# A change to a kernel

A Trainium2 kernel in Tile. Each change is traced through the code before it is run; then its result is given, and at the end why.

## The inputs

From the reference program:

~~~python
kernel_name = 'mk_recurrent_d1_jaxref_r2_9a3359'
_drawn_inputs = setup_inputs
def setup_inputs(seed: int=0):
    np.random.seed(seed)
    _w = jnp.asarray
    def _L0_attn_setup():
        import jax, jax.numpy as jnp
        import numpy as np
        D_MODEL = 512
        N_HEADS = 16
        D_K = D_MODEL // N_HEADS
        WINDOW = 256
        NEG_INF = -1e+30
        key = jax.random.key(seed)
        ks = jax.random.split(key, 9)
        d = D_MODEL
        scale = 0.02
        return {'x': jax.random.normal(ks[0], (1, 1024, d), dtype=jnp.float32), 'Wq': jax.random.normal(ks[1], (d, d), dtype=jnp.float32) * scale, 'bq': jax.random.normal(ks[2], (d,), dtype=jnp.float32) * scale, 'Wk': jax.random.normal(ks[3], (d, d), dtype=jnp.float32) * scale, 'bk': jax.random.normal(ks[4], (d,), dtype=jnp.float32) * scale, 'Wv': jax.random.normal(ks[5], (d, d), dtype=jnp.float32) * scale, 'bv': jax.random.normal(ks[6], (d,), dtype=jnp.float32) * scale, 'Wo': jax.random.normal(ks[7], (d, d), dtype=jnp.float32) * scale, 'bo': jax.random.normal(ks[8], (d,), dtype=jnp.float32) * scale}
    _L0_attn_in = _L0_attn_setup()
    def _L0_ffn_setup():
        import jax, jax.numpy as jnp
        import numpy as np
        MAX_VAL = 100.0
        key = jax.random.key(seed)
        k1, k2, k3 = jax.random.split(key, 3)
        B, S, D_IN, D_OUT = (4, 4096, 512, 512)
        x = jax.random.normal(k1, (B, S, D_IN), dtype=jnp.float32)
        weights = jax.random.normal(k2, (D_OUT, D_IN), dtype=jnp.float32)
        scale = jnp.ones((D_OUT,), dtype=jnp.float32)
        bias = jax.random.normal(k3, (D_OUT,), dtype=jnp.float32)
        return {'x': x, 'weights': weights, 'scale': scale, 'bias': bias}
    _L0_ffn_in = _L0_ffn_setup()
    _d = {'L0_attn_x': _L0_attn_in['x'], 'L0_attn_Wq': _L0_attn_in['Wq'], 'L0_attn_bq': _L0_attn_in['bq'], 'L0_attn_Wk': _L0_attn_in['Wk'], 'L0_attn_bk': _L0_attn_in['bk'], 'L0_attn_Wv': _L0_attn_in['Wv'], 'L0_attn_bv': _L0_attn_in['bv'], 'L0_attn_Wo': _L0_attn_in['Wo'], 'L0_attn_bo': _L0_attn_in['bo'], 'L0_ffn_weights': _L0_ffn_in['weights'], 'L0_ffn_scale': _L0_ffn_in['scale'], 'L0_ffn_bias': _L0_ffn_in['bias']}
    _x0 = _d['L0_attn_x']
    _d['L0_attn_x'] = jax.random.normal(jax.random.fold_in(jax.random.key(seed), 1), (8, 1024, 512), dtype=_x0.dtype)
    del _x0
    return _d
def setup_inputs(seed=0):
    import zlib
    import numpy as np
    out = dict(_drawn_inputs(seed))
    spreads = {'L0_ffn_scale': (1.0, 0.2)}
    factors = {'L0_attn_bq': 22.212, 'L0_attn_bk': 64.0, 'L0_ffn_bias': 3.253}
    for name, (base, spread) in spreads.items():
        noise = np.random.default_rng([zlib.crc32(name.encode()), seed]).standard_normal(out[name].shape)
        drawn = base * np.exp(spread * noise) if base else spread * noise
        out[name] = jnp.asarray(drawn.astype(out[name].dtype))
    for name, factor in factors.items():
        out[name] = (out[name] * factor).astype(out[name].dtype)
    return out
~~~

## The kernel

This version passes the check below. Parts that the changes do not touch are left out, as marked.

~~~python
import math
from contextlib import ExitStack
import concourse.bass as bass
import concourse.tile as tile
from concourse import mybir
from concourse.masks import make_identity
from concourse._compat import with_exitstack
F32 = mybir.dt.float32
F32R = mybir.dt.float32r
BF16 = mybir.dt.bfloat16
AF = mybir.ActivationFunctionType
ALU = mybir.AluOpType
AX = mybir.AxisListType
P = 128
B = 8
L = 1024
D = 512
H = 16
DK = D // H
WINDOW = 256
NT = L // P
NC = D // P
NH = P // DK
HALF = 512
# ... lines 25 to 57 left out
LAST = {1: 6, 0: 8}
TOTAL = {1: 0, 0: 7}
@with_exitstack
def tile_gated_window_attention(
    ctx: ExitStack,
    tc: tile.TileContext,
    x: bass.AP,
    wq: bass.AP,
    bq: bass.AP,
    wk: bass.AP,
    bk: bass.AP,
    wv: bass.AP,
    bv: bass.AP,
    wo: bass.AP,
    bo: bass.AP,
    fw: bass.AP,
    fscale: bass.AP,
    fbias: bass.AP,
    out: bass.AP,
):
    nc = tc.nc
    PSUM = bass.MemoryType.PSUM
    def pool(name, bufs, **kw):
        return ctx.enter_context(tc.tile_pool(name=name, bufs=bufs, **kw))
    const = pool("const", 1)
    xpool = pool("xpool", 5)
    xres = pool("xres", 3)
# ... lines 85 to 98 stand in the diff
    ctx.enter_context(tc.manual_schedule())
    def head_rows(h):
        return slice(h * DK, (h + 1) * DK)
    def bank(name, dtype=F32, n=512):
        return ps_t.tile([P, n], dtype, tag="bank", name=name)
    def temp(name):
        return tmp.tile([P, D], F32, tag="tmp", name=name)
    def tokens(a, b, it):
        return a[b].rearrange("(w m) d -> m w d", w=NW)[it * MT : (it + 1) * MT]
    xt = {}
    def load_x(b, it):
        where, tag = (vpool, "v") if (b, it // 4) == (0, 1) else (xpool, "x")
        t = where.tile([P, D], F32, tag=tag, name=f"x_{b}_{it}")
        nc.sync.dma_start(t, tokens(x, b, it))
        xt[b, it] = t
    staged = {}
    def fetch_weight(name, src, tiles, queue):
        staged[name] = [t[:, o, :] for t in tiles for o in range(t.shape[1])]
        n = D // len(tiles)
        for i, t in enumerate(tiles):
            queue.dma_start(t, src[i * n : (i + 1) * n, :].rearrange("(o p) d -> p o d", p=P))
    def chunks(where, tag, name):
        t = where.tile([P, NC, D], F32, tag=tag, name=name)
        return [t[:, 0:2, :], t[:, 2:4, :]]
    for it in range(4):
# ... lines 124 to 130 left out
    for it in range(4, NT):
# ... lines 132 to 135 left out
    rows = {}
# ... lines 137 to 139 left out
        rows[name] = t
    fetch_weight(
        "wo", wo,
        [heads.tile([P, 1, D], F32, tag="a0", name=f"wo_st_{o}") for o in range(NC)], nc.sync,
    )
    ident = const.tile([P, P], F32, name="ident")
# ... lines 146 to 153 left out
    after = const.tile([P, P], BF16, name="after")
# ... lines 155 to 173 left out
    class Work:
        def __init__(
            self, cost, run, split=None, edge=False, late=False, ready=None, turn=False,
            opens=False, closes=False, slow=False,
        ):
            self.cost, self.run, self.split = cost, run, split
            self.edge, self.late, self.turn = edge or turn, late, turn
            self.opens, self.closes, self.slow = opens, closes, closes and slow
            self.ready = ready or (lambda: True)
            self.early = False
    wT = {}
    copies = [0]
    def evacuate(dst, src):
        copies[0] += 1
        if copies[0] % 2:
            nc.vector.tensor_copy(dst, src)
        else:
            nc.scalar.copy(dst, src)
    def turn_weight(name):
        def turn(c):
            if c == 0:
                wT[name] = const.tile(
                    [P, NC, D], F32R if name == "fw" else F32, name=f"{name}T"
                )
            dst = wT[name]
            if name == "wk" and c % 2:
                ps = ps_a.tile([P, 512], F32, tag="av", name=f"wkT_{c}")
            else:
                ps = bank(f"{name}T_{c}")
            for o in range(NC):
                nc.tensor.transpose(
                    ps[:, o * P : (o + 1) * P], staged[name][o][:, c * P : (c + 1) * P], ident
                )
            if name == "fw":
# ... lines 208 to 220 stand in the diff
        mv, rstd, shift_by = {}, {}, {}
        def stats(i, it):
            if i == 0:
                mv[0] = small.tile([P, 4, 2], F32, tag="mv", name=f"mv_{b}_{half}")
            st = small.tile([P, 6], F32, tag="st", name=f"st_{b}_{it}")
            nc.vector.bn_stats(st, xt[b, it])
            nc.vector.bn_aggr(mv[0][:, i, :], st)
        def scale(lo=0, hi=4):
            if lo == 0:
                rstd[0] = small.tile([P, 4], F32, tag="rstd", name=f"rstd_{b}_{half}")
            r = rstd[0][:, lo:hi]
            nc.gpsimd.tensor_scalar(r, mv[0][:, lo:hi, 1], EPS, None, ALU.add)
# ... lines 233 to 235 left out
            shift_by[0] = small.tile([P, 4], F32, tag="nmr", name=f"nmr_{b}_{half}")
            scaled.add((b, half))
            nc.gpsimd.tensor_tensor(shift_by[0], mv[0][:, :, 0], rstd[0], ALU.mult)
            nc.gpsimd.tensor_scalar(shift_by[0], shift_by[0], -1.0, None, ALU.mult)
        def normalise(i, it):
            x = xt[b, it]
            normed.add((b, it))
            if b == 0:
                nc.vector.tensor_scalar(
                    x, x, mv[0][:, i, 0:1], rstd[0][:, i : i + 1], ALU.subtract, ALU.mult
# ... lines 246 to 250 left out
        def turn(i, it):
            if (b, half) not in xnT:
                xnT[b, half] = seq.tile([P, NC, HALF], F32, tag="xnT", name=f"xnT_{b}_{half}")
            turned.add((b, it))
            ps = bank(f"xnT_ps_{b}_{it}")
            x = xt.pop((b, it))
            normed.discard((b, it))
            for c in range(NC):
                nc.tensor.transpose(ps[:, c * P : (c + 1) * P], x[:, c * P : (c + 1) * P], ident)
            nc.scalar.copy(
                xnT[b, half][:, :, i * P : (i + 1) * P], ps.rearrange("p (c t) -> p c t", c=NC)
            )
# ... lines 263 to 268 left out
    def xn_cols(b, it):
        return xnT[b, it // 4][:, :, (it % 4) * P : (it % 4 + 1) * P]
    vt, qt, kt, gd = {}, {}, {}, {}
    def product(name, pairs, cost, after, ready=None, slow=False):
        hold = []
        n = len(pairs)
        def chunk(i, lo=0, hi=512):
            if i == 0 and lo == 0:
                hold.append(bank(name))
            lhsT, rhs = pairs[i]()
            for q in range(NH):
                cols = head_rows(q)
                nc.tensor.matmul(
                    hold[0][cols, lo:hi], lhsT=lhsT[:, cols], rhs=rhs[:, lo:hi],
                    start=(i == 0 and lo == 0), stop=(i == n - 1), skip_group_check=True,
                )
            if i == n - 1 and hi == 512:
                after(hold[0])
        def work(i):
            def piece(lo, hi, split=None):
                return Work(
                    (hi - lo) / 512 * cost, lambda: chunk(i, lo, hi), split, ready=ready,
                    opens=i == 0 and lo == 0, closes=i == n - 1 and hi == 512, slow=slow,
                )
            def split(part):
                at = min(max(64 * math.ceil(part / cost * 8 - 0.3), 192), 320)
# ... lines 295 to 311 stand in the diff
            if (b, g) not in into:
                into[b, g] = qk.tile([P, L], F32, tag=which, name=f"{which}_{b}_{g}")
            nc.scalar.activation(
                into[b, g][:, half * HALF : (half + 1) * HALF], ps, AF.Identity,
                bias=bias[:, g : g + 1], scale=1.0,
            )
        return product(
            f"{which}_ps_{b}_{g}_{half}",
            [
                (lambda c=c: (wT[w][:, c, g * P : (g + 1) * P], xnT[b, half][:, c, :]))
                for c in range(NC)
            ],
            0.86,
# ... lines 325 to 336 stand in the diff
            y[0] = temp(f"y_{b}_{it}")
            nc.vector.tensor_tensor(ps, ps, rows["fscale"], ALU.mult)
            nc.vector.tensor_tensor(y[0], ps, rows["fbias"], ALU.add)
            nc.gpsimd.tensor_scalar(y[0], y[0], MAX_VAL, -MAX_VAL, ALU.min, ALU.max)
        def squash():
            t[0] = temp(f"t_{b}_{it}")
            nc.scalar.activation(t[0], y[0], AF.Tanh, scale=0.5)
        def finish():
            nc.vector.scalar_tensor_tensor(t[0], t[0], 1.0, y[0], ALU.add, ALU.mult)
            if b not in gd:
                gd[b] = spill.tile([NT, P, D], F32, tag="g", name=f"g_{b}")
            nc.sync.dma_start(gd[b][it], t[0])
        squash = Work(0, squash, ready=lambda: 0 in y)
        finish = Work(0, finish, ready=lambda: 0 in t)
        hold = []
        def passes(i):
            if i == 0:
                hold.append(bank(f"y_ps_{b}_{it}"))
            for c in range(NC):
                nc.tensor.matmul(
                    hold[0], lhsT=part[i][:, c, :], rhs=wT["fw"][:, c, :],
# ... lines 358 to 363 stand in the diff
            passes(1)
        if plain:
            main = product(
                f"y_ps_{b}_{it}",
                [(lambda c=c: (xn_cols(b, it)[:, c, :], wT["fw"].bitcast(F32)[:, c, :]))
                 for c in range(NC)],
                0.86,
                after,
                slow=True,
            )
            return None, main, squash, finish
        halves = [
            Work(1.0, lambda: passes(0), edge=True, ready=lambda: bool(part), opens=True),
            Work(1.0, lambda: passes(1), ready=lambda: bool(hold), closes=True, slow=True),
        ]
        main = Work(
# ... lines 380 to 386 stand in the diff
    pm = const.tile([P, 2, NT, NH], F32, name="pm")
    nc.gpsimd.memset(pm, LOWEST)
    shift = {}
    def quad(name):
        return ps_q.tile([P, NH, 512], F32, tag="quad", name=name)
    def maxima_quad(b, g, n):
        sc = quad(f"s_{b}_{g}_{n}")
        at, fresh = 0, False
        for i, lo, hi in S_QUADS[n]:
            w = hi - lo
            if lo <= i * P < hi:
                for h in range(NH):
                    nc.tensor.matmul(
                        sc[:, h, at + w - P : at + w],
                        lhsT=place_of[head_rows(h), :],
                        rhs=after[head_rows(h), :],
                        start=not fresh,
                        stop=False,
                        skip_group_check=True,
                    )
                fresh = True
            at += w
        at = 0
        for i, lo, hi in S_QUADS[n]:
            w = hi - lo
            for h in range(NH):
                nc.tensor.matmul(
# ... lines 414 to 418 left out
                    skip_group_check=True,
# ... lines 420 to 422 left out
        at = 0
# ... lines 424 to 429 left out
    def shift_parts(half):
        its = slice(half * 4, half * 4 + 4)
        m = small.tile([P, 4, NH, 4], F32, tag="m", name="m", bufs=2)
        part = mt.rearrange("p i (h r) -> p i h r", h=NH)[:, its]
        both = pm.rearrange("p c i h -> p i h c")[:, its]
        def reduce(out, of, op=ALU.add, **kw):
# ... lines 436 to 445 left out
        ps = bank(f"mT_ps_{b}_{g}_{half}", BF16)
# ... lines 447 to 452 left out
        at, segs = 0, []
# ... lines 454 to 461 left out
        for k, (f, j, lo, w, at) in enumerate(segs):
# ... lines 463 to 472 left out
        for f, j, lo, w, at in segs:
# ... lines 474 to 483 left out
        for f, j, lo, w, at in segs:
# ... lines 485 to 502 left out
    aT = {}
    def attend_quad(b, g, n):
        segs, _ = segments(n)
        for k, (f, j, lo, w, at) in enumerate(segs):
# ... lines 507 to 509 left out
            for h in range(NH):
                nc.tensor.matmul(
# ... lines 512 to 516 left out
                    skip_group_check=True,
                )
    def add_probs(b, g, n):
        def add(f, m, lo, w, at):
            t, p = pts[b, g, TOTAL[f]], pts[b, g, m]
            n_at_once = max(HALF // w, 1)
            for h in range(0, NH, n_at_once):
                hs = slice(h, h + n_at_once)
                nc.gpsimd.tensor_tensor(
                    t[:, hs, lo : lo + w], t[:, hs, lo : lo + w], p[:, hs, at : at + w], ALU.add
                )
        for f, j, lo, w, at in segments(n)[0]:
# ... lines 529 to 536 left out
    def keep_sum(b, g, f, ps):
        aT[b, g, f] = heads.tile([P, HALF], F32, tag=f"a{f}", name=f"aT_{b}_{g}_{f}")
        nc.scalar.copy(aT[b, g, f], ps)
    def sum_keys(b, g, f):
        ps = bank(f"sum_{b}_{g}_{f}")
        for h in range(NH):
            nc.tensor.matmul(
# ... lines 544 to 548 left out
                skip_group_check=True,
            )
        keep_sum(b, g, f, ps)
    sums = {}
    def sum_quad(b, g, n):
        segs, _ = segments(n)
        for k, (f, j, lo, w, at) in enumerate(segs):
            first = n == FIRST[f]
            last = n == LAST[f] and all(s[0] != f for s in segs[k + 1 :])
            if first:
                sums[f] = bank(f"sum_{b}_{g}_{f}")
            for h in range(NH):
                nc.tensor.matmul(
                    sums[f][head_rows(h), lo : lo + w],
                    lhsT=ones,
                    rhs=pts[b, g, n][:, h, at : at + w],
                    start=first,
                    stop=last,
                    skip_group_check=True,
                )
            if last:
                keep_sum(b, g, f, sums[f])
# ... lines 571 to 582 stand in the diff
            nc.sync.dma_start(g, gd[b][it])
            xr = xres.tile([P, D], F32, tag="io", name=f"xb_{b}_{it}")
            nc.sync.dma_start(xr, tokens(x, b, it))
            back[it] = g, xr
        def after(ps):
            gb, xr = back.pop(it)
            s = temp(f"s_{b}_{it}")
            nc.vector.tensor_tensor(ps, ps, rows["bo"], ALU.add)
# ... lines 591 to 601 stand in the diff
        def ahead():
            nc.gpsimd.tensor_tensor(s, gb, rows["bo"], ALU.mult)
            nc.gpsimd.tensor_tensor(xr, xr, s, ALU.add)
        def rest():
            for part, queue in enumerate((nc.sync, nc.scalar)):
                at = slice(part * 256, part * 256 + 256)
                ps = bank(f"o_ps_{b}_{it}_{part}")
                for g in range(NC):
                    for h in range(NH):
                        cols = slice((it % 4) * P + h * DK, (it % 4) * P + (h + 1) * DK)
# ... lines 612 to 618 stand in the diff
                        )
                nc.vector.tensor_tensor(s[:, at], ps[:, 0:256], gb[:, at], ALU.mult)
                nc.vector.tensor_tensor(s[:, at], s[:, at], xr[:, at], ALU.add)
                queue.dma_start(tokens(out, b, it)[:, :, at], s[:, at])
        return ahead, rest
    def row_work():
        wide = []
        def spread():
            wide.append(temp("bvb").rearrange("p (c t) -> p c t", c=NC))
# ... lines 628 to 653 stand in the diff
        def __init__(self, at, main):
            self.at, self.main, self.head, self.tail = at, main, [], []
            self.early = False
        def work(self):
            def free(fns):
                return [fn if isinstance(fn, Work) else Work(0, fn) for fn in fns]
            works = free(self.head) + self.main + free(self.tail)
            for w in works:
# ... lines 662 to 667 stand in the diff
        for word in text.split():
            kind, number = word[0], word.strip("'")[1:]
            bb = b + word.count("'")
            i = len(blocks)
            if kind == "|":
                for block in blocks:
                    block.early = block.early or block.at == (b, g)
                continue
            if kind == "N":
                half = int(number)
                stats, scale, normalise, turn = norm_work(b + 1, half)
                for k in range(4):
                    done = lambda key=(b + 1, 4 * half + k): key in normed
                    there = lambda key=(b + 1, 4 * half + k): key in xt
                    link(
                        i - 5 + (2 + k // 2 if half else 0) + k // 2,
                        Work(0, stats[k], late=True, ready=there),
                    )
                    by = lambda key=(b + 1, half): key in scaled
                    link(i + half + max(1, k), Work(0, normalise[k], ready=by))
                    link(i + half + 2 + k, Work(0.5, turn[k], turn=True, ready=done))
                link(i - 2 + 2 * half, Work(0, scale, late=True, ready=there))
                continue
            if kind == "-":
# ... lines 692 to 712 stand in the diff
    for b in range(B):
        for g in range(NC):
            n0 = len(blocks)
            plan(b, g, (OPENING if b == 0 else STEADY if b + 1 < B else CLOSING)[g])
            if b + 1 == B:
                continue
            if g == 0:
                for it in range(4):
                    link(n0 + 1 + it, lambda b=b, it=it: load_x(b + 1, it))
            elif g == 1:
                for k in range(4):
                    ready = lambda key=(b + 1, k - 1): key[1] < 0 or key in turned
                    fn = lambda b=b, it=4 + k: load_x(b + 1, it)
                    link(n0 + 5 + k, Work(0, fn, ready=ready), True)
    for i, fn, tail in links:
        block = blocks[min(max(i, 0), len(blocks) - 1)]
        if isinstance(fn, Work) and fn.cost:
            block.main.insert(len(block.main) - 1, fn)
        elif tail or i >= len(blocks):
            block.tail.append(fn)
        else:
            block.head.append(fn)
    def beside(b, g):
        return [work for block in blocks if block.at == (b, g) for work in block.work()]
    class Beside:
        def __init__(self, work, own):
            self.work = list(work)
            self.own = list(own)
# ... lines 741 to 749 left out
        def fill(self, want, kept=None, early=False, turns=1):
            spent, edge, put_off = 0.0, [], []
            since, slow, next_open = 9.0, False, False
            while self.work:
# ... lines 754 to 789 left out
                if w.closes:
                    since, slow, next_open = 0.0, w.slow, False
# ... lines 792 to 815 left out
    for _ in range(24):
        nc.tensor.transpose(warm[:, 0:P], ident, ident)
    for fn in turn_weight("wk"):
        fn()
    ps = bank("bias_ps")
    nc.tensor.transpose(ps[:, 0 : 3 * NC], bias_r, ident[0 : 3 * NC, 0 : 3 * NC])
    nc.scalar.copy(bias_c, ps[:, 0 : 3 * NC])
    stats, scale, normalise, turn = norms[0]
# ... lines 824 to 829 left out
    for k in range(4):
        turn[k]()
    for w in heads_work(0, 0, 0, "k"):
        w.run()
# ... lines 834 to 838 left out
        scale(k, k + 2)
    for fn in turn_weight("wq"):
        fn()
    for w in heads_work(0, 0, 0, "q"):
        w.run()
    for k in range(4):
        norms[1][2][k]()
        norms[1][3][k]()
    for w in heads_work(0, 0, 1, "q"):
        w.run()
# ... lines 849 to 862 stand in the diff
        if n == 6:
            shift_parts(1)
        if n == NQ - 1:
            shift_parts(0)
        start.fill(start.share())
        if n == 7:
            shift_rows(0, 0, 1)
    start.fill(1e9)
    steps = [(b, g, n) for b in range(B) for g in range(NC) for n in range(NQ)]
    for s, (b, g, n) in enumerate(steps):
        last = (b, g) == (B - 1, NC - 1)
        nxt = None if last else (b, g + 1) if g + 1 < NC else (b + 1, 0)
        old = None if (b, g) == (0, 0) else (b, g - 1) if g else (b - 1, NC - 1)
        turn = {0: (b, g, 0), 7: (*nxt, 1) if nxt else None}.get(n)
        add = {LAST[1] + 2: None if last else (b, g, 1), 2: (*old, 0) if old else None}.get(n)
        now, kept = side(b, g), []
        mine = now.own[0]
        share = now.share()
        line = [now, side(*nxt)] if nxt else [now]
        def fill(want, kept=None, turns=1):
            spent = 0.0
            for one in line:
                if spent < want - 0.1:
                    spent += one.fill(want - spent, kept, one is not now, turns)
# ... lines 887 to 890 left out
        if s:
            attend_quad(*steps[s - 1])
            if last and n:
                sum_quad(*steps[s - 1])
            else:
                add_probs(*steps[s - 1])
        if add:
            sum_keys(*add)
            invert(*add, 0)
        if n == 0 and old is not None:
            invert(*old, 1, 2)
            invert(*old, 1, 3)
        first = nxt is not None and turn and now.closes_slowly(1.2 - mine)
# ... lines 904 to 912 stand in the diff
        if nxt is not None:
            maxima_quad(*nxt, n)
            if n == 6:
                shift_parts(1)
            if n == 8:
                shift_parts(0)
        if add:
            invert(*add, 1)
        if old is not None:
            if n == 0:
# ... lines 923 to 928 left out
        if last and n == LAST[1] + 1:
            for part in range(4):
                invert(b, g, 1, part)
            normalise_heads(b, g, 1)
        for w in kept:
            w.run()
# ... lines 935 to 940 left out
        if n == NQ - 1:
# ... lines 942 to 945 left out
            continue
        for w in behind[:2]:
            w.run()
        del behind[:2]
    b, g = B - 1, NC - 1
    attend_quad(b, g, NQ - 1)
    sum_quad(b, g, NQ - 1)
    units = {it: output_work(b, it) for it in range(NT)}
    order = (4, 5, 6, 7, 0, 1, 2, 3)
    units[4][0]()
    for i, it in enumerate(order):
        if i + 1 < NT:
            units[order[i + 1]][0]()
        if it < 4:
            invert(b, g, 0, it)
            normalise_heads(b, g, 0, it)
        if it == order[-1]:
            rest()
            continue
# ... lines 965 to 972 stand in the diff
    "L0_attn_bq",
    "L0_attn_Wk",
    "L0_attn_bk",
    "L0_attn_Wv",
    "L0_attn_bv",
    "L0_attn_Wo",
    "L0_attn_bo",
    "L0_ffn_weights",
    "L0_ffn_scale",
    "L0_ffn_bias",
]
_OUTS = [((B, L, D), "float32")]
def kernel(**inputs):
# ... lines 986 to 992 left out
    for name in _INS:
        a = _np.ascontiguousarray(inputs[name])
        arrays[f"in_{name}_dram"] = a
        args.append(
            nc.dram_tensor(
# ... lines 998 to 1000 left out
    for i, (shape, dtype) in enumerate(_OUTS):
        dt = _mybir.dt.from_np(_np.dtype(dtype))
        args.append(nc.dram_tensor(f"out_{i}_dram", shape, dt, kind="ExternalOutput").ap())
# ... lines 1004 to 1008 left out
~~~

## The check

Each version is built for the chip and then run in the instruction-level simulator with its race detector on. The run must end, and the outputs must be finite and agree with the reference within bounds. A version can fail by a data race, a semaphore race, a deadlock, NaN or inf, wrong values, a read of memory that it has not written, or a refusal by the build. The simulator fills memory that was never written with NaN and refuses most reads of bytes that still belong to an earlier tile. Tile gives a tile its slot at its first write; tiles of one tag take their slots in the order in which the code first writes them, while other ready work may be reordered; a deadlock over slots is found when the kernel is built.

## Change 1, to the kernel above

~~~diff
--- before.py
+++ after.py
@@ -85,14 +85,18 @@
     seq = pool("seq", 2)
     vpool = pool("vpool", 12)
     qk = pool("qk", 3)
-    heads = pool("heads", 6)
+    heads = pool("heads", 5)
     probs = pool("probs", 2)
     total = pool("total", 1)
     tmp = pool("tmp", 5)
     parts = pool("parts", 1)
+    raw = pool("raw", 3)
+    sums_p = pool("sums", 1)
+    wvo = pool("wvo", 1)
     rows_p = pool("rows", 1)
     small = pool("small", 4)
     spill = pool("spill", 2, space=bass.MemoryType.DRAM)
+    kept_w = pool("kept_w", 1, space=bass.MemoryType.DRAM)
     ps_q = pool("ps_q", 1, space=PSUM)
     ps_a = pool("ps_a", 2, space=PSUM)
     ps_t = pool("ps_t", 2, space=PSUM)
@@ -208,13 +212,61 @@
                 sg = temp(f"sign_{c}")
                 nc.vector.tensor_scalar(sg, ps, 0.0, 2.0, ALU.is_ge, ALU.mult)
                 nc.vector.tensor_scalar(dst[:, c, :], sg, -1.0, None, ALU.add)
-            elif name == "wo":
-                nc.scalar.mul(dst[:, c, :], ps, 0.5)
             elif name == "wk":
                 nc.scalar.copy(dst[:, c, :], ps)
             else:
                 evacuate(dst[:, c, :], ps)
         return [lambda c=c: turn(c) for c in range(NC)]
+    BLOCKS = ("A11", "A12", "A22", "S1", "S2", "S3", "S4")
+    wb, block_d = {}, {}
+    def wb_tile(name):
+        wb.update(name=None, turned=None, summed=False)
+        wb["tile"] = wvo.tile([P, len(BLOCKS), NC // 2, 256], F32, tag="w", name=f"{name}_blocks")
+        for i, block in enumerate(BLOCKS):
+            wb[block] = wb["tile"][:, i]
+    def a21_tile(name, where, tag):
+        t = where.tile([P, D], F32, tag=tag, name=name)
+        wb["A21"] = t.rearrange("p (c e) -> p c e", c=NC // 2)
+    def w_part(c, part):
+        return wb[("A11", "A21", "A12", "A22")[c // 2 * 2 + part]][:, c % 2, :]
+    def turn_blocks(name):
+        def turn(c):
+            if c == 0:
+                wb_tile(name)
+                a21_tile(f"{name}_a21", raw, "r")
+            ps = bank(f"{name}T_{c}")
+            for o in range(NC):
+                nc.tensor.transpose(
+                    ps[:, o * P : (o + 1) * P], staged[name][o][:, c * P : (c + 1) * P], ident
+                )
+            by = 0.5 if name == "wo" else 1.0
+            nc.scalar.mul(w_part(c, 0), ps[:, 0:256], by)
+            nc.vector.tensor_scalar(w_part(c, 1), ps[:, 256:512], by, None, ALU.mult)
+            wb["turned"] = c
+        return [lambda c=c: turn(c) for c in range(NC)]
+    def sum_blocks():
+        for out, a, b, op in (
+            ("S1", "A21", "A22", ALU.add),
+            ("S3", "A11", "A21", ALU.subtract),
+            ("S2", "S1", "A11", ALU.subtract),
+            ("S4", "A12", "S2", ALU.subtract),
+        ):
+            nc.vector.tensor_tensor(wb[out], wb[a], wb[b], op)
+        wb["summed"] = True
+    def keep_blocks(name):
+        n = len(BLOCKS)
+        block_d[name] = kept_w.tile([P, n + 1, D], F32, tag=name, name=f"{name}_d")
+        nc.sync.dma_start(block_d[name][:, 0:n, :], wb["tile"].rearrange("p n c e -> p n (c e)"))
+        nc.sync.dma_start(block_d[name][:, n, :], wb["A21"].rearrange("p c e -> p (c e)"))
+        wb["name"] = name
+    def load_blocks(name, last=False):
+        n = len(BLOCKS)
+        wb_tile(name)
+        nc.sync.dma_start(wb["tile"].rearrange("p n c e -> p n (c e)"), block_d[name][:, 0:n, :])
+        if last:
+            a21_tile("a21_last", xpool, "x")
+            nc.sync.dma_start(wb["A21"].rearrange("p c e -> p (c e)"), block_d[name][:, n, :])
+        wb["name"] = name
     xnT, scaled, normed, turned = {}, set(), set(), set()
     def norm_work(b, half):
         its = range(4 * half, 4 * half + 4)
@@ -295,17 +347,102 @@
                 return [piece(0, at), piece(at, 512)]
             return piece(0, 512, split)
         return [work(i) for i in range(n)]
-    def values_work(b, it):
-        def after(ps):
-            vt[b, it] = vpool.tile([P, D], F32, tag="v", name=f"v_{b}_{it}")
-            nc.scalar.copy(vt[b, it], ps)
-        return product(
-            f"v_ps_{b}_{it}",
-            [(lambda c=c: (xn_cols(b, it)[:, c, :], wT["wv"][:, c, :])) for c in range(NC)],
-            0.86,
-            after,
-            lambda: (b, it) in turned,
-        )
+    defer = [None]
+    def later(fn):
+        if defer[0] is None:
+            fn()
+        else:
+            defer[0].append(Work(0, fn))
+    def plus(out, a, b):
+        nc.vector.tensor_tensor(out, a, b, ALU.add)
+    class Pair:
+        def __init__(self, name, weights, x, there, close):
+            self.name, self.weights, self.x, self.there, self.close = name, weights, x, there, close
+            self.prepared = False
+            self.t, hold = {}, []
+            phases = (
+                (("X11", "A11"), ("X22", "S4")),
+                (("T2", "S2"), ("T3", "S3")),
+                (("T1", "S1"), ("T4", "A22")),
+                (("X21", "A12"),),
+            )
+            def matmul(k, part, c):
+                if part == 0 and c == 0:
+                    hold.append(bank(f"{name}_ps_{k}"))
+                lhs, rhs = phases[k][part]
+                for q in range(NH):
+                    cols = head_rows(q)
+                    nc.tensor.matmul(
+                        hold[k][cols, part * 256 : part * 256 + 256],
+                        lhsT=self.chunk(lhs, c)[:, cols], rhs=wb[rhs][:, c, :],
+                        start=(part == 0 and c == 0), stop=(c == 1), skip_group_check=True,
+                    )
+                if part + 1 == len(phases[k]) and c == 1:
+                    close(k, hold[k])
+            ready = lambda: self.prepared and wb["name"] == weights
+            atoms = [
+                Work(
+                    0.43, lambda k=k, part=part, c=c: matmul(k, part, c), ready=ready,
+                    opens=part == 0 and c == 0, closes=part + 1 == len(parts_k) and c == 1,
+                    slow=k == 3,
+                )
+                for k, parts_k in enumerate(phases)
+                for part in range(len(parts_k))
+                for c in range(2)
+            ]
+            self.halves = [atoms[:8], atoms[8:]]
+        def chunk(self, what, c):
+            t = self.t[what]
+            return t[c] if isinstance(t, list) else t[:, c, :]
+        def prepare(self):
+            t = self.t
+            t.update(self.x())
+            for i in range(1, 5):
+                t[f"T{i}"] = sums_p.tile([P, 2, P], F32, tag=f"t{i}", name=f"{self.name}_t{i}")
+            for out, a, b in (
+                ("T1", "X12", "X11"), ("T2", "X22", "T1"), ("T3", "X22", "X12"), ("T4", "X21", "T2"),
+            ):
+                if not isinstance(t[a], list):
+                    nc.vector.tensor_tensor(t[out], t[a], t[b], ALU.subtract)
+                    continue
+                for c in range(2):
+                    nc.vector.tensor_tensor(
+                        self.chunk(out, c), self.chunk(a, c), self.chunk(b, c), ALU.subtract
+                    )
+            self.prepared = True
+        def then_prepare(self, other):
+            self.halves[1].insert(4, Work(0, other.prepare, ready=other.there))
+    LO, HI = slice(0, 256), slice(256, 512)
+    def raw_copy(r, k, ps, name):
+        r[k] = raw.tile([P, D], F32, tag="r", name=f"{name}_r{k}")
+        nc.scalar.copy(r[k], ps)
+    def values_pair(b, i, j):
+        name = f"v_{b}_{i}"
+        r = {}
+        def x():
+            return {
+                f"X{d + 1}{n + 1}": xn_cols(b, it)[:, 2 * d : 2 * d + 2, :]
+                for d in range(2) for n, it in enumerate((i, j))
+            }
+        def first_sums():
+            plus(r[1][:, LO], r[0][:, LO], r[1][:, LO])
+            plus(r[1][:, HI], r[1][:, LO], r[1][:, HI])
+        def more_sums():
+            for it in (i, j):
+                vt[b, it] = vpool.tile([P, D], F32, tag="v", name=f"v_{b}_{it}")
+            plus(vt[b, i][:, HI], r[1][:, HI], r[2][:, HI])
+            plus(vt[b, j][:, HI], r[1][:, HI], r[2][:, LO])
+            plus(r[2][:, LO], r[1][:, LO], r[2][:, LO])
+            plus(vt[b, j][:, LO], r[2][:, LO], r[0][:, HI])
+        def close(k, ps):
+            if k < 3:
+                raw_copy(r, k, ps, name)
+                if k:
+                    later(first_sums if k == 1 else more_sums)
+            else:
+                last = lambda: plus(vt[b, i][:, LO], ps[:, LO], r[0][:, LO])
+                last() if (b, i) in vt else later(last)
+        return Pair(name, "wv", x, lambda: (b, i) in turned and (b, j) in turned, close)
     def heads_work(b, g, half, which):
         w, bias, into = {"q": ("wq", bq_c, qt), "k": ("wk", bk_c, kt)}[which]
         def after(ps):
@@ -325,12 +462,14 @@
             after,
             lambda: all((b, half * 4 + i) in turned for i in range(4)),
         )
+    busy, gate_order = set(), []
     def gate_work(b, it, plain=False):
         part, y, t = {}, {}, {}
         def split():
+            busy.add(gate_order.pop(0))
             src = xn_cols(b, it)
             for i in range(2):
-                part[i] = parts.tile([P, NC, P], F32R, tag=f"x{i}", name=f"x{i}_{b}_{it}", bufs=2)
+                part[i] = parts.tile([P, NC, P], F32R, tag=f"x{i}", name=f"x{i}_{b}_{it}")
             nc.scalar.copy(part[0], src)
             nc.gpsimd.tensor_tensor(part[1], src, part[0].bitcast(F32), ALU.subtract)
         def after(ps):
@@ -358,6 +497,7 @@
                     start=(i == 0 and c == 0), stop=(i == 1 and c == NC - 1),
                 )
             if i:
+                busy.clear()
                 after(hold[0])
         def both():
             passes(0)
@@ -380,7 +520,10 @@
             2.0, both, lambda _: halves, edge=True, ready=lambda: bool(part),
             opens=True, closes=True, slow=True,
         )
-        split = Work(0, split, ready=lambda: (b, it) in turned)
+        gate_order.append((b, it))
+        split = Work(
+            0, split, ready=lambda: (b, it) in turned and not busy and gate_order[0] == (b, it)
+        )
         return split, [main], squash, finish
     mt = const.tile([P, NT, P], BF16, name="mt")
     nc.gpsimd.memset(mt, 0.0)
@@ -571,12 +714,63 @@
     def invert(b, g, f, part):
         r = aT[b, g, f][:, part * P : (part + 1) * P]
         nc.vector.reciprocal(r, r)
+    whole = set()
     def normalise_heads(b, g, f, part=None):
+        whole.add((b, g, f))
         cols = slice(0, HALF) if part is None else slice(part * P, (part + 1) * P)
         nc.vector.tensor_tensor(
             aT[b, g, f][:, cols], av[b, g, f][:, cols], aT[b, g, f][:, cols], ALU.mult
         )
     back = {}
+    x_in = x
+    def output_pair(b, i, j):
+        name = f"o_{b}_{i}"
+        f = i // 4
+        r, s, io = {}, {}, {}
+        def x():
+            def cols(d, it):
+                at = slice((it % 4) * P, (it % 4 + 1) * P)
+                return [aT[b, 2 * d + c, f][:, at] for c in range(2)]
+            return {f"X{d + 1}{n + 1}": cols(d, it) for d in range(2) for n, it in enumerate((i, j))}
+        def fetch(what, it):
+            io[what, it] = xres.tile([P, D], F32, tag="io", name=f"{what}_{b}_{it}")
+            nc.sync.dma_start(io[what, it], gd[b][it] if what == "gb" else tokens(x_in, b, it))
+        def first_fetch():
+            fetch("gb", j)
+            fetch("xb", j)
+            fetch("gb", i)
+        def finish(it):
+            nc.vector.tensor_tensor(s[it], s[it], io["gb", it], ALU.mult)
+            nc.gpsimd.tensor_tensor(s[it], s[it], io["xb", it], ALU.add)
+            nc.sync.dma_start(tokens(out, b, it), s[it])
+        def first_sums():
+            plus(r[1][:, LO], r[0][:, LO], r[1][:, LO])
+            both = r[0].rearrange("p (n e) -> p n e", n=2)
+            plus(both, both, rows["bo"][:, LO].unsqueeze(1).to_broadcast([P, 2, 256]))
+            plus(r[1][:, HI], r[1][:, LO], r[1][:, HI])
+            plus(r[1][:, HI], r[1][:, HI], rows["bo"][:, HI])
+        def more_sums():
+            for it in (j, i):
+                s[it] = temp(f"s_{b}_{it}")
+            plus(s[j][:, HI], r[1][:, HI], r[2][:, LO])
+            plus(r[2][:, LO], r[1][:, LO], r[2][:, LO])
+            plus(s[j][:, LO], r[2][:, LO], r[0][:, HI])
+            finish(j)
+            fetch("xb", i)
+            plus(s[i][:, HI], r[1][:, HI], r[2][:, HI])
+        def close(k, ps):
+            if k < 3:
+                raw_copy(r, k, ps, name)
+                if k:
+                    later(first_sums if k == 1 else more_sums)
+            else:
+                last = lambda: plus(s[i][:, LO], ps[:, LO], r[0][:, LO])
+                last() if i in s else later(last)
+                later(lambda: finish(i))
+        there = lambda: all((b, g, f) in whole for g in range(NC))
+        pair = Pair(name, "wo", x, there, close)
+        pair.halves[0].insert(0, Work(0, first_fetch))
+        return pair
     def output_work(b, it):
         def fetch():
             g = xres.tile([P, D], F32, tag="io", name=f"gb_{b}_{it}")
@@ -591,11 +785,22 @@
             nc.vector.tensor_tensor(s, ps, gb, ALU.mult)
             nc.gpsimd.tensor_tensor(s, s, xr, ALU.add)
             nc.sync.dma_start(tokens(out, b, it), s)
-        pairs = [
-            (lambda g=g: (aT[b, g, it // 4][:, (it % 4) * P : (it % 4 + 1) * P], wT["wo"][:, g, :]))
-            for g in range(NC)
-        ]
-        return fetch, product(f"o_ps_{b}_{it}", pairs, 0.86, after, lambda: it in back, True)
+        def matmuls():
+            ps = bank(f"o_ps_{b}_{it}")
+            for g in range(NC):
+                for part in range(2):
+                    for h in range(NH):
+                        cols = slice((it % 4) * P + h * DK, (it % 4) * P + (h + 1) * DK)
+                        nc.tensor.matmul(
+                            ps[head_rows(h), part * 256 : part * 256 + 256],
+                            lhsT=aT[b, g, it // 4][:, cols],
+                            rhs=w_part(g, part),
+                            start=(g == 0 and part == 0),
+                            stop=(g == NC - 1),
+                            skip_group_check=True,
+                        )
+            after(ps)
+        return fetch, matmuls
     def last_output(b, it):
         gb, xr = back.pop(it)
         s = temp(f"s_{b}_{it}")
@@ -612,7 +817,7 @@
                         nc.tensor.matmul(
                             ps[head_rows(h), 0:256],
                             lhsT=aT[b, g, it // 4][:, cols],
-                            rhs=wT["wo"][:, g, at],
+                            rhs=w_part(g, part),
                             start=(g == 0),
                             stop=(g == NC - 1),
                             skip_group_check=True,
@@ -628,26 +833,48 @@
             nc.vector.tensor_copy(wide[0], bv_c.unsqueeze(2).to_broadcast([P, NC, P]))
         def after(ps):
             nc.vector.scalar_tensor_tensor(rows["bo"], rows["bo"], 0.5, ps, ALU.mult, ALU.add)
-        return spread, product(
-            "bo_ps", [(lambda c=c: (wide[0][:, c, :], wT["wo"][:, c, :])) for c in range(NC)], 0.86, after,
-            lambda: bool(wide), True,
+        hold = []
+        def chunk(c):
+            if c == 0:
+                hold.append(bank("bo_ps"))
+            for part in range(2):
+                for q in range(NH):
+                    cols = head_rows(q)
+                    nc.tensor.matmul(
+                        hold[0][cols, part * 256 : part * 256 + 256],
+                        lhsT=wide[0][:, c, cols], rhs=w_part(c, part),
+                        start=(c == 0 and part == 0), stop=(c == NC - 1), skip_group_check=True,
+                    )
+            if c == NC - 1:
+                after(hold[0])
+        there = lambda: wb["turned"] == NC - 1
+        return (
+            [Work(0, spread, ready=there), Work(0, sum_blocks, ready=there)]
+            + [
+                Work(
+                    0.86, lambda c=c: chunk(c), ready=lambda: bool(wide),
+                    opens=c == 0, closes=c == NC - 1, slow=True,
+                )
+                for c in range(NC)
+            ]
+            + [Work(0, lambda: keep_blocks("wo"), ready=lambda: wb["summed"])]
         )
     STEADY = (
-        "V4 G2 V5 q20 | V7 G3 V6 k20 q21 G4 k21",
-        "O4 G5 O5 | q30 N0 k30 O6 q31 G6 k31 G7",
-        "N1 O7 O0 | O1 k00' V0' q00' O2 O3 q01'",
-        "k01' V1' | q11' G0' V2' k10' G1' V3' k11' q10'",
+        "V45 G2 | q20 V67 Lo G3 k20 q21 G4 k21",
+        "O45 G5 O67 | q30 N0 k30 q31 G6 k31 N1 G7",
+        "O01 O23 Lv | k00' q00' k01' q01'",
+        "V01' G0' | q11' V23' k10' G1' k11' q10'",
     )
     OPENING = (
-        "V2 G0 V3 V4 G1 V5 V7 V6 G2 k20 q21 k21",
-        "G3 q20 q30 N0 k30 | G4 q31 G5 k31 G6 V0'",
-        "G7 N1 V1' | k00' q00' W0 V2' W1 V3' W2 q01' W3",
-        "k01' G0' R | q11' k10' G1' k11' q10'",
+        "V23 G0 V45 | V67 G1 k20 G2 q21 k21",
+        "G3 W0 q20 W1 G4 | q30 W2 N0 k30 W3 R G5 q31 Lv N1 G6 k31",
+        "G7 V01' | k00' q00' k01' q01'",
+        "G0' V23' | q11' k10' G1' k11' q10'",
     )
     CLOSING = (
-        "V4 V5 | q20 V7 V6 k20 q21 k21",
-        "O4 O5 | q30 k30 O6 q31 O7 k31",
-        "H2 O0 H3 O1 H4 O2 H5 O3 H6 H7 |",
+        "V45 V67 Lo | q20 k20 q21 k21",
+        "O45 | q30 k30 O67 q31 k31",
+        "H2 O01 H3 H4 O23 H5 H6 H7 |",
         "-",
     )
     class Block:
@@ -662,6 +889,7 @@
                 w.early = self.early
             return works
     blocks, links = [], []
+    pairs = [values_pair(0, 0, 1)]
     def link(i, fn, tail=False):
         links.append((i, fn, tail))
     def plan(b, g, text):
@@ -692,21 +920,30 @@
                 main = []
             elif kind in "qk":
                 main = heads_work(bb, int(number[0]), int(number[1]), kind)
-            elif kind == "V":
-                main = values_work(bb, int(number))
+            elif kind in "VO":
+                it, jt = (int(n) for n in number)
+                pair = values_pair(bb, it, jt) if kind == "V" else output_pair(b - 1, it, jt)
+                pairs[-1].then_prepare(pair)
+                pairs.append(pair)
+                blocks.append(Block((b, g), pair.halves[0]))
+                main = pair.halves[1]
+            elif kind == "L":
+                blocks[-1].main.append(
+                    Work(
+                        0, lambda name=f"w{number}": load_blocks(name, b + 1 == B),
+                        ready=lambda name=f"w{number}": name in block_d,
+                    )
+                )
+                continue
             elif kind == "W":
-                main = [Work(0.5, turn_weight("wo")[int(number)], edge=True)]
+                main = [Work(0.5, turn_blocks("wo")[int(number)], edge=True)]
             elif kind == "R":
-                spread, main = row_work()
-                link(i - 3, spread)
-            elif kind == "O":
-                fetch, main = output_work(b - 1, int(number))
-                link(i - 1, fetch)
+                main = row_work()
             else:
                 split, main, squash, finish = gate_work(bb, int(number), kind == "H")
                 if split is not None:
                     link(i - 3, split)
-                later = 1 if b in (0, B - 1) else 0
+                later = 1 if b == 0 else 0
                 link(i + 2 + later, squash)
                 link(i + 3 + later, finish)
             blocks.append(Block((b, g), main))
@@ -849,14 +1086,14 @@
     def woven(works, turns):
         turns = [Work(0.5, fn) for fn in turns]
         return works[:2] + turns[:1] + works[2:] + turns[1:]
-    wv_turns, fw_turns = turn_weight("wv"), turn_weight("fw")
+    wv_turns, fw_turns = turn_blocks("wv"), turn_weight("fw")
     start = heads_work(0, 0, 1, "k")
     start += woven(heads_work(0, 1, 1, "q"), wv_turns[:2])
     start += woven(heads_work(0, 1, 0, "k"), wv_turns[2:])
-    start += values_work(0, 0)
+    start += [Work(0, sum_blocks), Work(0, lambda: keep_blocks("wv")), Work(0, pairs[0].prepare)]
     start += woven(heads_work(0, 1, 1, "k"), fw_turns[:2])
     start += woven(heads_work(0, 1, 0, "q"), fw_turns[2:])
-    start += values_work(0, 1)
+    start += pairs[0].halves[0] + pairs[0].halves[1]
     start = Beside(start, [0] * NQ)
     for n in range(NQ):
         maxima_quad(0, 0, n)
@@ -904,9 +1141,11 @@
         if first:
             shift_rows(*turn)
         want = max(1.2 - mine, 0.0) if nxt else share
+        defer[0] = kept
         spent = fill(want, kept, 0)
         if nxt and spent < want - 0.5:
             spent += fill(want - spent, kept)
+        defer[0] = None
         share -= spent
         if turn and not first:
             shift_rows(*turn)
@@ -965,8 +1204,7 @@
         if it == order[-2]:
             ahead, rest = last_output(b, order[-1])
             ahead()
-        for w in units[it][1]:
-            w.run()
+        units[it][1]()
 _INS = [
     "L0_attn_x",
     "L0_attn_Wq",
~~~

### Trace

1. The hunks, in order.
- Pools: `heads` 6 to 5; new `raw` 3, `sums` 1, `wvo` 1, DRAM `kept_w` 1.
- Weights: `wv` and `wo` leave `const`. Seven blocks go to `wvo` tag "w", and A21 to `raw` tag "r" or `xpool` tag "x". `keep_blocks` and `load_blocks` spill and reload them.
- Values: `values_pair` and class `Pair`, a seven-product scheme using tags t1..t4, "r" and "bank".
- Gates: `parts` 2 to 1 buffers, with `busy` and `gate_order`.
- Output: `output_pair`, its "io" tiles, a direct `output_work`, and `w_part` in `last_output`.
- `row_work`: bo chunks on blocks.
- Plans rewritten; `V`, `O` and `L` parsed anew; start and tail follow; `defer` wraps two `fill` calls.

2. SBUF space, per partition. Two [P,4,512] fp32 tiles leave `const`: -16 KiB. `heads` has tags a0 and a1 at 2 KiB each: -4 KiB. `parts` loses one 2 KiB buffer on each of two tags: -4 KiB. Added: `raw` 6, t1..t4 4, and `wvo` 7*2*256*4 = 14 KiB. The net is 0, so space closes.

3. Is the algebra right? `w_part` maps c//2=0, part 1 to A21 and c//2=1, part 0 to A12. So i LO = X11·A11 + X21·A12 and i HI = X11·A21 + X21·A22; j uses X12 and X22.
- Phase 0 gives P1 and X22·S4. Phase 1 gives T2·S2 and T3·S3. Phase 2 gives T1·S1 and T4·A22. Phase 3 gives X21·A12.
- `first_sums` forms U2 = P1 + T2·S2, then U3 = U2 + T3·S3.
- `more_sums` gives i HI = U3 + T4·A22 and j HI = U3 + T1·S1. It gives j LO = U2 + T1·S1 + X22·S4.
- T4 = X21 - T2 carries the sign that makes the plus right. This is Winograd's form.
- For outputs, bo LO is added to r0 after U2 is formed, so each output gets it once. bo HI enters r[1] HI once. The values close.

4. PSUM groups. `start=(part == 0 and c == 0)` clears the bank's bits for quadrant q on the first matmul only. The second half has clear bits and overwrites at c=0, then adds at c=1. The Trainium skill's PSUM page gives exactly this idiom for groups with disjoint columns. The four row slices q occupy separate quadrants. GpSimd additions touch only SBUF. Closed.

5. T tiles and weights. `then_prepare` inserts the next prepare at index 4 of `halves[1]`. That half starts with phase 2's four atoms, so T1..T4 have been read by then. Phase 3 reads only X21. The `wb["name"] == weights` test holds back a pair until its blocks are loaded. `Lo` and `Lv` are appended after the preceding pair's last atom. `load_blocks` without `last` leaves A21 unloaded, but pair phases never read A21. The last batch loads it into `xpool`, and the tail's `w_part` reads that. Closed. One point stays open: V67 of batch 0 holds the prepare of V01', which needs batch 1 turned in g=1. How `fill` treats unready work is left out.

6. Gate buffers. The split waits for `not busy and gate_order[0] == (b, it)`, and `passes(1)` clears `busy`. Planned order is G0..G7, then G0' G1', matching `gate_order`; plain gates return before the append. One buffer suffices.

7. io and raw. An output pair fetches gb_j, xb_j and gb_i, filling three slots. xb_i comes after `finish(j)` has freed gb_j. A21 of wo holds one raw slot until `keep_blocks("wo")`, which does not depend on a later raw tile. No cycle appears.

8. Does `heads` with 5 slots hold the aT tiles? `keep_sum` allocates tag a0 for f=0. `add` gives `2: (*old, 0)`, so aT[b,g-1,0] is first written at step (b,g,2).
- aT[b-1,0..3,0] occupy four slots; the last is written at (b,0,2).
- aT[b,0,0] at (b,1,2) takes the fifth.
- aT[b,1,0] at (b,2,2) needs the slot of aT[b-1,0,0].
With 6 slots this need came one group later, at (b,3,2), when all outputs of g=2 had been issued.

9. Who reads aT[b-1,0,0] last? O23's first atom, X11 with c=0, where X11 is `aT[b, 2*d+c, f]` with d=0. For b=0 the holders are the `wo_st` tiles. W0..W3 now stand in g=1, before (0,2,2), so that batch closes. For tag a1, aT[b,1,1] at (b,1,8) needs O67's phase 0, which stands early in g=1; this closes too.

10. The steady plan has "O01 O23 Lv |" at the head of g=2. O23's first atom ends at 14*0.43 + 0.5 (a turn of N0) + 0.43 = 6.95 cost units. The group holds about 28 units. Steps 0 and 1, at an even share over nine, give about 6.2. The work is marked early and may have been pulled into g=1, so this is close but may hold.

11. The closing plan for g=2 is "H2 O01 H3 H4 O23 H5 H6 H7 |". Before O23 stand H2 (3.44), O01 (6.02), H3 and H4 (6.88), about 16.3 units. The group totals about 32.7 units, or 3.6 per step, so two steps cover about 7.3. Nine or more units would have to be borrowed during g=1, which has its own 26 units. The share formula and the limit on borrowing are left out, but the printed `line = [now, side(*nxt)]` turns to the next group only for what `now` leaves unspent.

12. What follows if O23 is issued after (7,2,2)? `nc.scalar.copy(aT[7,1,0], ps)` on ScalarE waits for release of aT[6,0,0], whose last reader is a later TensorE matmul of O23. Before it on TensorE stand `attend_quad` calls for later steps. They read `pts`, whose producing lines are left out; if ScalarE makes the probabilities, those instructions sit behind the blocked copy. The ScalarE queue is strict FIFO by the Trainium skill's TensorE page. The code sits under `manual_schedule`, and the tile takes its slot at this first write. ScalarE would wait on TensorE and TensorE on ScalarE, a slot cycle that the build finds.

13. Weighing. Arithmetic, PSUM bits and space close. The single-buffer gates close as well. The weak place is the sixth `heads` buffer, removed while O23 in the closing plan stays behind three H gates. The pace of `fill` is unseen, so this is likely rather than certain. Expected result: a deadlock over the a0 slots at batch 7, g=2.

Verdict before the run: it deadlocks (chance of passing: 36 in 100).

### Result

The version passed the check.

## Why change 1 passed

A near version deadlocked:

~~~text
DeadlockException: Deadlock detected!
Tile q_1_1_2892 (needed by I-2893, InstActivation from kernel.py::450) is waiting for a slot of tag 'q' of pool 'qk' (bufs=3); all of that tag's slots are held by q_0_2_1481, q_0_3_1811, q_1_0_2643.
Tile mT_ps_0_3_1_2899 (needed by I-2900, InstMatmult from kernel.py::590) is waiting for a slot of tag 'bank' of pool 'ps_t' (bufs=2); all of that tag's slots are held by q_ps_1_1_1_2814, y_ps_1_0_2894.
If the tiles on a line above must be live at the same time, raise bufs= for their tag or give some of them another tag.
  line 1240, in kernel: with _tile.TileContext(nc) as tc:
~~~

From that version to this one:

~~~diff
--- before.py
+++ after.py
@@ -441,5 +441,6 @@
                     later(first_sums if k == 1 else more_sums)
             else:
-                plus(vt[b, i][:, LO], ps[:, LO], r[0][:, LO])
+                last = lambda: plus(vt[b, i][:, LO], ps[:, LO], r[0][:, LO])
+                last() if (b, i) in vt else later(last)
         return Pair(name, "wv", x, lambda: (b, i) in turned and (b, j) in turned, close)
     def heads_work(b, g, half, which):
@@ -764,5 +765,6 @@
                     later(first_sums if k == 1 else more_sums)
             else:
-                plus(s[i][:, LO], ps[:, LO], r[0][:, LO])
+                last = lambda: plus(s[i][:, LO], ps[:, LO], r[0][:, LO])
+                last() if i in s else later(last)
                 later(lambda: finish(i))
         there = lambda: all((b, g, f) in whole for g in range(NC))
@@ -859,19 +861,19 @@
         )
     STEADY = (
-        "V45 G2 q20 | V67 Lo G3 k20 q21 G4 k21",
+        "V45 G2 | q20 V67 Lo G3 k20 q21 G4 k21",
         "O45 G5 O67 | q30 N0 k30 q31 G6 k31 N1 G7",
         "O01 O23 Lv | k00' q00' k01' q01'",
-        "V01' q11' | G0' V23' k10' G1' k11' q10'",
+        "V01' G0' | q11' V23' k10' G1' k11' q10'",
     )
     OPENING = (
         "V23 G0 V45 | V67 G1 k20 G2 q21 k21",
-        "G3 W0 q20 W1 G4 q30 W2 N0 k30 W3 | R G5 q31 Lv N1 G6 k31",
+        "G3 W0 q20 W1 G4 | q30 W2 N0 k30 W3 R G5 q31 Lv N1 G6 k31",
         "G7 V01' | k00' q00' k01' q01'",
-        "q11' G0' V23' | k10' G1' k11' q10'",
+        "G0' V23' | q11' k10' G1' k11' q10'",
     )
     CLOSING = (
         "V45 V67 Lo | q20 k20 q21 k21",
         "O45 | q30 k30 O67 q31 k31",
-        "H2 O01 H3 O23 H4 H5 H6 H7 |",
+        "H2 O01 H3 H4 O23 H5 H6 H7 |",
         "-",
     )
@@ -942,5 +944,5 @@
                 if split is not None:
                     link(i - 3, split)
-                later = 1 if b in (0, B - 1) else 0
+                later = 1 if b == 0 else 0
                 link(i + 2 + later, squash)
                 link(i + 3 + later, finish)
~~~

The easiest place to break it was the three-slot "q" ring (`qk = pool("qk", 3)`). Blocks before "|" become early through `block.early = block.early or block.at == (b, g)`. `fill(want - spent, kept, one is not now, turns)` can then draw them into the preceding group.

The near version had "q11' G0' V23' |" in the opening g=3, so q11' could run during (0,2). Its message shows q_1_1 waiting while q_0_2, q_0_3 and q_1_0 hold all the slots. The product q_ps_1_1_1 and y_ps_1_0 hold both banks, so mT_ps_0_3_1, which `turn` asks for at n=7 of g=2, gets none. The remaining readers of q_0_2 likely stand behind that on TensorE.

The passing plan reads "G0' V23' | q11' ...", so q11' is not early and group 2 is past when it is issued. The same repair moves q20 in STEADY g=0, q11' in STEADY g=3, and q30 in OPENING g=1.

The rule comes from the message and the code: under `manual_schedule`, a tile's first write must not be issued ahead of the last readers of the slot it needs when those readers stand behind work that waits for that write, here through the banks.

The `heads` cut also holds in this run. What stands in front of O23 is early, so (7,1) may draw on it.

On a chip. No chip run of this version is shown, and a pass in the simulator leaves that open.

The trace in hindsight. Step 11 went wrong. It charged "H2 O01 H3 H4" in front of O23 against the "about 7.3" units of two g=2 steps, and treated the nine units left over as unlikely to be borrowed from g=1. The whole CLOSING g=2 row stands before "|", hence is early, and `line = [now, side(*nxt)]` lets g=1 draw on it. The amount drawn was never formed, yet step 12 built a cycle on it, with ScalarE's role in `pts` only supposed. That supported a doubt, not a forecast of deadlock. Step 5 also misplaces one load: in OPENING g=1, `Lv` follows q31, so it is appended to that product's block and not to a pair.

No step visited the `qk` ring. Comparing each q block's side of "|" with `tag=which` and three buffers would have shown where early work was dangerous, and that this diff keeps every q block that first writes a tile behind the bar: the early q20 in OPENING g=1 only fills the other half of the tile that q21 opened in g=0.

Step 9 says O67 "stands early in g=1". In CLOSING it stands after "|", behind O45, q30 and k30: 12.9 of 25.8 units. At an even share of about 2.9 it would still precede step 8. The space sum in step 2 recounts correctly: 24 KiB removed, 24 KiB added.

To carry over. When a change reorders a work plan or cuts `bufs`, list for each ring which blocks may be drawn into the previous group, and check that the old slot's last reader is issued before each new tile's first write.
